# A change to a kernel

A Trainium2 kernel in raw Bass. Each change is traced through the code before it is run; then its result is given, and at the end why.

## The inputs

The reference program's inputs, by name, type and shape:

~~~text
x: float32 [4, 512, 256]
ctx_2048: float32 [4, 1601, 512]
mask_BxS2_if0: int32 [4, 1601]
L0_xattn_W_in: float32 [256, 256]
L0_xattn_b_in: float32 [256]
L0_xattn_g_res: float32 [256]
L0_xattn_g_init: float32 [512]
L0_ffn_gate_w: float32 [256, 8]
L0_ffn_w1: float32 [8, 256, 1024]
L0_ffn_w3: float32 [8, 256, 1024]
L0_ffn_w2: float32 [8, 1024, 256]
~~~

## The kernel

This version passes the check below. Parts that the changes do not touch are left out, as marked.

~~~python
import math
from contextlib import ExitStack
import numpy as np
import concourse.bass as bass
from concourse import mybir
P = 128
B, S, D = 4, 512, 256
S2, CD = 1601, 512
E, F = 8, 1024
T = B * S
TPB = S // P
PAIRS = TPB // 2
KD, KF = D // P, F // P
HALF = F // 2
EPS_LN, EPS_RMS, EPS_LOGP = 1e-5, 1e-5, 1e-3
# ... lines 16 to 26 stand in the diff
def build(nc, x, ctx, lens, w_in, b_in, g_res, g_init, gate_w, w1, w3, w2, out):
    f32, f32r, bf16 = mybir.dt.float32, mybir.dt.float32r, mybir.dt.bfloat16
    i32, u8, u32 = mybir.dt.int32, mybir.dt.uint8, mybir.dt.uint32
    ALU, ACT, AX = mybir.AluOpType, mybir.ActivationFunctionType, mybir.AxisListType
    ds = bass.ds
    logp = np.float32(-EPS_LOGP)
    dt = np.float32(-np.log(-np.expm1(logp)))
    a, c = float(np.exp(-dt)), float(np.exp(logp))
    decay = [c * a ** k for k in range(P) if c * a ** k >= float(np.finfo(np.float32).tiny)]
    stack = ExitStack()
    with stack:
        def sb(name, shape, dtype, on=stack):
            return on.enter_context(nc.sbuf_tensor(name, shape, dtype))
        def sem(name):
            return stack.enter_context(nc.semaphore(name))
        z_dram = nc.dram_tensor("z_rows", (T + P, D), f32, kind="Internal").ap()
        depool_dram = [nc.dram_tensor(f"depool_rows{b}", (S, D), f32, kind="Internal").ap() for b in range(B)]
# ... lines 44 to 49 left out
        ids_f = sb("ids_f", [P, T // P + 1], f32)
        neg_half = sb("neg_half", [P, 2 * TPB], f32)
        win = sb("win", [P, KD, D], f32)
        gres = sb("gres", [P, KD], f32)
        gate = sb("gate", [P, KD, E], f32)
        ginit = sb("ginit", [P, D], f32)
        bin_ = sb("bin", [P, D], f32)
        zeros = sb("zeros", [P, D], f32)
        UP = 2 * KD * F
        RAW = UP + KF * D
        raw = sb("raw", [P, 2, RAW], f32)
        raw_up = raw[:, :, 0:UP].rearrange("p s (m k f) -> p s m k f", m=2, k=KD)
        raw_dn = raw[:, :, UP:RAW].rearrange("p s (k d) -> p s k d", k=KF)
        raw_chunk = raw[:, :, :].rearrange("p s (m c) -> p (s m) c", m=3)
        with ExitStack() as early:
            batch = sb("batch", [P, 4, TPB, D], f32, early)
# ... lines 66 to 68 left out
            hi_idx, hi_w = (lists[:, a:a + N_LIST * v * TABLE].rearrange("p (n v c) -> p n v c", v=v, c=TABLE)
                            for a, v in ((0, 2), (N_LIST * 2 * TABLE, 3)))
        hT = sb("hT", [P, 2, 2, KF, P], f32r)
        hT_hi, hT_lo = hT[:, 0], hT[:, 1]
        gact = sb("gact", [P, F], f32)
        hmul = sb("hmul", [P, F], f32)
        dep, hp = (t[:, :].rearrange("p (j d) -> p j d", d=D) for t in (gact, hmul))
        with ExitStack() as early:
            sb("first_slot", [P, 2, RAW], f32, early)
            x_all = sb("x_all", [P, B * TPB, D], f32, early)
            ctx_sb = sb("ctx_sb", [P, 2, TPB, CD], f32, early)
            z = sb("z", [P, 2, TPB, D], f32, early)
            onehot_lo = sb("onehot_lo", [P, 2, CH, P], bf16, early)
# ... lines 82 to 84 left out
            hi_eq = early_rows[:, 0:N_LIST * TABLE].rearrange("p (n c) -> p n c", c=TABLE)
            startm = early_rows[:, N_LIST * TABLE:N_LIST * (TABLE + 2 * E)].bitcast(f32)\
# ... lines 87 to 90 left out
        dn_hi, dn_lo = (split[:, :, n, UP:RAW].rearrange("p s (k d) -> p s k d", k=KF) for n in range(2))
# ... lines 92 to 120 left out
        number = sb("number", [P, TABLE], f32)
        unused = sb("unused", [P, TABLE], f32)
# ... lines 123 to 125 left out
        idx_all = sb("idx_all", [P, TABLE], i32)
        w_all = sb("w_all", [P, TABLE], f32)
        NBC = B * CH
        with ExitStack() as early:
            ln_i = sb("ln_i", [P, B, CH], i32, early)
            ln_f = sb("ln_f", [P, 4, B, CH], f32, early)
            keep = sb("keep", [P, 4 * NBC], f32, early)
            ln_s = sb("ln_s", [P, 4, B, CH], f32, early)
            ln_c = sb("ln_c", [P, 4, NBC], i32, early)
            ln_t = sb("ln_t", [P, NBC], i32, early)
# ... lines 136 to 142 stand in the diff
        plugi = sb("plugi", [P, B * TPB], i32)
        n_i = sb("n_i", [P, E], i32)
        nblk = sb("nblk", [P, E], f32)
        cum = sb("cum", [P, E], f32)
        start = sb("start", [P, E], f32)
        stepm = sb("stepm", [P, 4, E], f32)
        steps = sb("steps", [P, 4], f32)
        low = sb("low", [P, 4], f32)
        fields = sb("fields", [P, 8], f32)
        weights = sb("weights", [P, 8], f32)
        word = sb("word", [P, 1], f32)
        table = sb("table", [1, TABLE], i32)
        blocks_i = sb("blocks_i", [1, 1], i32)
# ... lines 156 to 158 left out
        xblk = sb("xblk", [P, 2, D], f32)
        xT_hi = sb("xT_hi", [P, 2, KD, P], f32r)
        xT_lo = sb("xT_lo", [P, 2, KD, P], f32r)
        yblk = sb("yblk", [P, 2, D], f32)
        iota_i = yblk[:, 0, 0:P].bitcast(i32)
        ids_i = yblk[:, 1, 0:T // P + 1].bitcast(i32)
        bank = [stack.enter_context(nc.psum_tensor(f"bank{n}", [P, HALF], f32)) for n in range(8)]
# ... lines 166 to 172 left out
        p_idx = bank[7][:, 256:256 + 2 * TABLE]
        p_w = bank[5][:, 0:3 * TABLE]
        p_word = bank[4][0:1, 0:TABLE]
        p_win = bank[2]
        p_gate, p_lin = [bank[0], bank[2]], [bank[1], bank[3]]
        p_hT = bank[4:6]
        p_xT = bank[6][:, 0:D]
        p_y = bank[7][:, 0:D]
        names = """lens_in small_in consts keep_ready bytes_ready iota_ready wT_ready scan_ready prefix_ready
            carry_step onehot_ready count_ready bmask_ready plugmm_ready plug_ready gw_ready pad_ready
            ids_ready base_step affine_step sq_ready st1_ready mv1_ready vin_ready rs_ready nb1_ready
            hn_ready tn_ready hnT_ready hp_ready depmm_ready dep_ready hmm_ready xd_ready x1_ready
            st2_ready mv2_ready vin2_ready rs2_ready nb2_ready z_ready tz_ready zT_ready logit_mm
            logit_ready top_ready topi_ready topf_ready gap_ready egap_ready den_ready
            wts_ready oh_ready picked_ready rank_mm posf_ready posm_ready rank_ready
            lohot_ready hi_step tile_step part_step list_mm idx_step fields_ready word_ready word_mm
# ... lines 189 to 195 stand in the diff
        ctx_in = [sem(f"ctx_in{b}") for b in range(B)]
        dep_rows = [sem(f"dep_rows{b}") for b in range(B)]
# ... lines 198 to 203 stand in the diff
        def raw_load(eng, e, slot, signal, parts=(0, 1, 2)):
            for m in parts:
                to = raw_dn[:, ds(slot, 1)] if m == 2 else raw_up[:, ds(slot, 1), m]
                eng.dma_start(to, (w1, w3, w2)[m][ds(e, 1)].rearrange("o (k p) n -> p (o k) n", p=P))\
                   .then_inc(signal, 16)
        def step_word(eng, i):
            entry, top = table[0:1, ds(i, 1)], (3 << CHUNK_BIT) - 1
            if eng is nc.tensor:
                return eng.value_load(entry).with_bounds(min_val=0, max_val=top)
            return eng.value_load(entry, min_val=0, max_val=top)
        def expert(word):
            return word & (E - 1)
        def chunk_of(word):
            return (word >> CHUNK_BIT).with_bounds(min_val=0, max_val=2)
        def expert_before(word):
            return (word >> PREV_BIT) & (E - 1)
# ... lines 220 to 241 stand in the diff
        def split_lo(dve, e, raw3, m, signal="lo_ready"):
            dve.wait_ge(s["hi_ready"], e * 3 + m + 1)
            dve.tensor_tensor(split_chunk[:, ds(raw3 * 2 + m + 3, 1)], raw_chunk[:, ds(raw3 + m, 1)],
                              split_chunk[:, ds(raw3 * 2 + m, 1)].bitcast(f32), ALU.subtract)\
               .then_inc(s[signal], 1)
        @block.sync
        def _(sp):
            sp.wait_ge(s["keep_ready"], 1)
            sp.dma_start(ln_i[0:FULL, :, :], lens[:, 0:FULL * CH].rearrange("b (p c) -> p b c", c=CH))\
              .then_inc(s["lens_in"], 16)
            sp.dma_start(ln_i[FULL:FULL + 1, :, 0:S2 - FULL * CH],
                         lens[:, FULL * CH:S2].unsqueeze(0)).then_inc(s["lens_in"], 16)
            def load_ctx(b):
                sp.dma_start(ctx_sb[:, b % 2], ctx[b, 0:S, :].rearrange("(j p) d -> p j d", p=P))\
                  .then_inc(ctx_in[b], 16)
            def load_x(b):
                sp.dma_start(x_all[:, b * TPB:(b + 1) * TPB, :], x[b].rearrange("(j p) d -> p j d", p=P))\
# ... lines 259 to 261 left out
            sp.dma_start(ginit[:, :], g_init[0:D].unsqueeze(0).broadcast_to([P, D])).then_inc(s["small_in"], 16)
            sp.dma_start(bin_[:, :], b_in.unsqueeze(0).broadcast_to([P, D])).then_inc(s["small_in"], 16)
            sp.dma_start(win[:, :, :], w_in.rearrange("(k p) n -> p k n", p=P)).then_inc(s["small_in"], 16)
            with nc.allow_non_contiguous_dma(reason="256 elements"):
                sp.dma_start(gres[:, :], g_res.rearrange("(k p) -> p k", p=P)).then_inc(s["small_in"], 16)
            sp.dma_start(gate[:, :, :], gate_w.rearrange("(k p) n -> p k n", p=P)).then_inc(s["small_in"], 16)
# ... lines 268 to 271 left out
            sp.wait_ge(s["pad_ready"], 1)
            sp.dma_start(z_dram[T:T + P, :], zeros[:, :]).then_inc(s["z_rows"], 16)
            parts = [(e, m) for e in range(2) for m in range(3)]
            for k in range(B + 2):
                if k >= 2:
                    b = k - 2
                    sp.wait_ge(s["x1_ready"], PAIRS * (b + 1))
                    sp.dma_start(out[b * S:(b + 1) * S, :].rearrange("(j p) d -> p j d", p=P),
                                 x_all[:, b * TPB:(b + 1) * TPB, :]).then_inc(s["x1_rows"], 16)
                if k + 2 < B:
                    sp.wait_ge(s["hp_ready"], TPB * (k + 1))
                    sp.wait_ge(s["sq_ready"], TPB * (k + 1))
                    load_ctx(k + 2)
                if k < B:
                    sp.wait_ge(s["dep_ready"], PAIRS * (k + 1))
                    sp.dma_start(depool_dram[k].rearrange("(j p) d -> p j d", p=P), dep)\
                      .then_inc(dep_rows[k], 16)
                if k >= 2:
                    sp.wait_ge(s["z_ready"], TPB * (b + 1))
                    sp.dma_start(z_dram[b * S:(b + 1) * S, :].rearrange("(j p) d -> p j d", p=P), z[:, b % 2])\
                      .then_inc(z_out[b], 16)
                for e, m in parts[max(k - 1, 0):k] if k < B + 1 else parts[k - 1:]:
                    raw_load(sp, e, e, s["raw_ready"] if e else s["raw_first"], (m,))
            sp.wait_ge(s["lo_first"], 3)
            sp.wait_ge(s["raw_ready"], RAW_SEM)
# ... lines 297 to 303 stand in the diff
                    settle(sp)
# ... lines 305 to 311 stand in the diff
            pool.memset(tri[:, :], 1.0).then_inc(s["affine_step"], 1)
            pool.memset(decayT[:, :], 0.0).then_inc(s["affine_step"], 1)
            pool.iota(iota_i, pattern=[[1, P]], base=0, channel_multiplier=0).then_inc(s["affine_step"], 1)
            pool.iota(ids_i, pattern=[[P, T // P + 1]], base=1, channel_multiplier=1)\
                .then_inc(s["affine_step"], 1)
            pool.memset(neg_half[:, :], -0.5).then_inc(s["affine_step"], 1)
            pool.wait_ge(s["affine_step"], 6)
            pool.affine_select(out=ident[:, :], in_=ident[:, :], compare_op=ALU.not_equal, fill=1.0,
                               base=0, pattern=[[-1, P]], channel_multiplier=1).then_inc(s["consts"], 1)
            pool.affine_select(out=tri[:, :], in_=tri[:, :], compare_op=ALU.is_gt, fill=0.0,
                               base=0, pattern=[[1, P]], channel_multiplier=-1).then_inc(s["consts"], 1)
            for k, v in enumerate(decay):
                if k:
                    pool.wait_ge(s["affine_step"], 6 + k)
                pool.affine_select(out=decayT[:, :], in_=decayT[:, :], compare_op=ALU.not_equal, fill=v,
                                   base=-k, pattern=[[1, 2 * P]], channel_multiplier=-1)\
# ... lines 328 to 336 stand in the diff
            def gather(b):
                pool.wait_ge(s["plug_ready"], 1)
                pool.wait_ge(dep_rows[b], 16)
                if b >= 2:
                    pool.wait_ge(s["xd_ready"], b - 1)
                for j in range(TPB):
                    n = b * TPB + j
                    pool.indirect_dma_start(dg[:, b % 2, j, :], None, depool_dram[b][:, :],
# ... lines 345 to 363 left out
            half = slice(0, B * TPB)
            pool.tensor_tensor(hi_idx[:, half, 1, :], hi_eq[:, half, :],
                               tiles_b[:, half].unsqueeze(2).broadcast_to([P, B * TPB, TABLE]), ALU.mult)\
                .then_inc(s["tile_step"], 1)
            split_lo(pool, 0, 0, 2, "lo_first")
            def block_rows(i, q):
                pool.wait_ge(s["gidx_ready"], i + 1)
                settle(pool)
                pool.indirect_dma_start(xblk[:, q, :], None, z_dram[:, :],
# ... lines 373 to 379 stand in the diff
                                        yblk[:, q, :], None, compute_op=ALU.add).then_inc(s["added_rows"], 16)
            pool.wait_ge(s["z_rows"], 16)
            for b in range(B):
                pool.wait_ge(z_out[b], 16)
# ... lines 384 to 390 stand in the diff
            pool.wait_ge(s["x1_rows"], 16 * B)
# ... lines 392 to 410 stand in the diff
            def squares(b):
                act.wait_ge(ctx_in[b], 16)
                for j in range(TPB):
                    n = b * TPB + j
                    if n >= 2:
                        act.wait_ge(s["sq_ready"], n - 1)
                    act.activation(xblk[:, n % 2, :].bitcast(bf16), ctx_sb[:, b % 2, j, :], ACT.Square,
# ... lines 418 to 426 left out
            def transposed_first(b):
                if b >= 2:
                    act.wait_ge(s["hmm_ready"], TPB * (b - 1))
                for n in range(PAIRS):
                    act.wait_ge(s["tn_ready"], b * TPB + 2 * n + 2)
                    act.activation(pair(hnT[b % 2], n), pT[n][:, :], ACT.Copy)\
# ... lines 433 to 441 left out
            def transposed_second(b):
                if b >= 1:
                    act.wait_ge(s["logit_mm"], b)
                for n in range(PAIRS):
                    act.wait_ge(s["tz_ready"], b * TPB + 2 * n + 2)
                    act.activation(pair(zT, n), pT[n][:, :], ACT.Copy)\
# ... lines 448 to 472 left out
                    exp_gap(k - 3)
            split_hi(act, 0, 2)
            act.wait_ge(s["table_ready"], 1)
            act.wait_ge(s["x1_rows"], 16 * B)
            for b in range(B):
                act.wait_ge(z_out[b], 16)
            def xT(i, q):
# ... lines 480 to 488 stand in the diff
                   .then_inc(s[f"silu{half}_done"], 1)
            def y(i, q):
                act.wait_ge(s["y_done"], i + 1)
                act.wait_ge(s["added_rows"], OUT_INIT + 16 * (i - 1))
# ... lines 493 to 505 stand in the diff
                    raw3 = ((e + 1) & 1) * 3
                    split_hi(act, raw3, chunk_of(word))
# ... lines 508 to 526 stand in the diff
            dve.memset(keep[:, :], 1.0).then_inc(s["keep_ready"], 1)
            dve.wait_ge(s["keep_ready"], 2)
            dve.memset(keep[:, :].rearrange("p (n c) -> p n c", c=CH)[:, :, 0:1], 0.0).then_inc(s["keep_ready"], 1)
            dve.memset(zeros[:, :], 0.0).then_inc(s["pad_ready"], 1)
            dve.memset(base[:, :], 0.0).then_inc(s["base_step"], 1)
            dve.memset(ones[:, :], 1.0).then_inc(s["bf16_ready"], 1)
            dve.memset(ones_b[:, :], 1.0).then_inc(s["bf16_ready"], 1)
            dve.wait_ge(s["affine_step"], 5)
# ... lines 535 to 537 left out
            dve.tensor_scalar(iota_m8[:, :], iota_f[:, 0:TPB], -8.0, None, ALU.add).then_inc(s["iota_ready"], 1)
            for n, value in enumerate((1, 1 << PREV_BIT, F_CHUNK, F_W2, F_W3, F_LOAD, F_RUN, 1 << CHUNK_BIT)):
# ... lines 540 to 547 left out
            def lengths():
# ... lines 549 to 553 left out
                dve.tensor_tensor_scan(ln_s[:, :, :, :].rearrange("p k b c -> p (k b c)"), keep[:, :],
                                       ln_f[:, :, :, :].rearrange("p k b c -> p (k b c)"), 0.0, ALU.mult, ALU.add)\
                   .then_inc(s["scan_ready"], 1)
                dve.wait_ge(s["prefix_ready"], 1)
                dve.tensor_tensor(ln_c[:, :, :].rearrange("p k (b c) -> p (k b) c", c=CH),
                                  ln_s[:, :, :, :].rearrange("p k b c -> p (k b) c"),
                                  p_prefix.unsqueeze(2).broadcast_to([P, 4 * B, CH]), ALU.add)\
                   .then_inc(s["carry_step"], 1)
                n = 1
                for k in range(4):
# ... lines 564 to 567 left out
                    if k < 3:
# ... lines 569 to 571 left out
                        dve.tensor_tensor(ln_c[:, k + 1, :], ln_c[:, k + 1, :], ln_t[:, :], ALU.add)\
# ... lines 573 to 576 left out
                dve.scalar_tensor_tensor(low, ln_b[:, 1, :], 256.0, ln_b[:, 0, :], ALU.mult, ALU.add)\
                   .then_inc(s["carry_step"], 1)
                dve.scalar_tensor_tensor(high, ln_b[:, 3, :], 256.0, ln_b[:, 2, :], ALU.mult, ALU.add)\
# ... lines 580 to 583 left out
                dve.tensor_scalar(idx, low, float(S - 1), None, ALU.add).then_inc(s["carry_step"], 1)
# ... lines 585 to 592 left out
                dve.tensor_tensor(ok, ok0, ok1, ALU.add).then_inc(s["carry_step"], 1)
                dve.tensor_copy(low, lo_i).then_inc(s["carry_step"], 1)
                dve.wait_ge(s["carry_step"], n + 11)
                dve.scalar_tensor_tensor(hif, ok, -8.0, hi_i, ALU.mult, ALU.add).then_inc(s["carry_step"], 1)
# ... lines 597 to 611 left out
            def plugs_end():
                dve.wait_ge(s["plugmm_ready"], 1)
                dve.tensor_scalar(plugf[:, :, :].rearrange("p b j -> p (b j)"), p_plug, -1.0, 0.0, ALU.add, ALU.max)\
# ... lines 615 to 618 left out
            def stats_first(b):
# ... lines 620 to 628 left out
                dve.tensor_scalar(vin[:, 0:TPB], sumsq[:, b % 2, :], 1.0 / CD, EPS_RMS, ALU.mult, ALU.add)\
                   .then_inc(s["vin_ready"], 1)
                dve.wait_ge(s["mv1_ready"], TPB * (b + 1))
                dve.tensor_scalar(vin[:, TPB:2 * TPB], mv1[:, :, 1], 1.0 + EPS_RMS, EPS_LN * EPS_RMS,
                                  ALU.mult, ALU.add).then_inc(s["vin_ready"], 1)
            def norm_first(b):
# ... lines 635 to 644 left out
                for j in range(TPB):
                    dve.scalar_tensor_tensor(hp[:, j, :], ctx_sb[:, b % 2, j, 0:D], rs[:, b % 2, j:j + 1],
                                             ginit[:, :], ALU.mult, ALU.mult).then_inc(s["hp_ready"], 1)
            def depooled(b):
                if b >= 1:
                    dve.wait_ge(dep_rows[b - 1], 16)
                for n in range(PAIRS):
                    dve.wait_ge(s["depmm_ready"], b * TPB + 2 * n + 2)
                    dve.tensor_tensor(dep[:, 2 * n:2 * n + 2, :], pD[n][:, :].rearrange("p (j d) -> p j d", d=D),
                                      bin_[:, :].unsqueeze(1).broadcast_to([P, 2, D]), ALU.add)\
                       .then_inc(s["dep_ready"], 1)
            def second(b):
# ... lines 657 to 659 left out
                dve.tensor_tensor(flat, flat, dg[:, b % 2].rearrange("p j d -> p (j d)"), ALU.add)\
# ... lines 661 to 663 left out
                for n in range(PAIRS):
                    dve.wait_ge(s["hmm_ready"], b * TPB + 2 * n + 2)
                    dve.tensor_tensor(pair(xb, n), pair(xb, n), pH[n][:, :], ALU.add).then_inc(s["x1_ready"], 1)
# ... lines 667 to 675 left out
                dve.tensor_scalar(vin2[:, :], mv2[:, :, 1], EPS_LN, None, ALU.add).then_inc(s["vin2_ready"], 1)
# ... lines 677 to 680 left out
            def route(b):
# ... lines 682 to 689 left out
                dve.tensor_tensor(gap[:, :], top[:, :, 1], top[:, :, 0], ALU.subtract).then_inc(s["gap_ready"], 1)
# ... lines 691 to 695 left out
                tiles = slice(b * TPB, (b + 1) * TPB)
# ... lines 697 to 701 left out
                dve.tensor_tensor(picked[:, :, :], oh[:, 0, tiles], oh[:, 1, tiles], ALU.add)\
                   .then_inc(s["picked_ready"], 1)
            def places(b):
                tiles = slice(b * TPB, (b + 1) * TPB)
                dve.wait_ge(s["egap_ready"], b + 1)
                dve.tensor_scalar(den[:, :], egap[:, :], 1.0, None, ALU.add).then_inc(s["den_ready"], 1)
# ... lines 708 to 714 left out
                dve.tensor_tensor(posf[:, :, :], p_rank.rearrange("p (j e) -> p j e", e=E),
                                  base[:, :].unsqueeze(1).broadcast_to([P, TPB, E]), ALU.add)\
                   .then_inc(s["posf_ready"], 1)
                dve.wait_ge(s["posf_ready"], b + 1)
                dve.tensor_tensor(base[:, :], base[:, :], p_total, ALU.add).then_inc(s["base_step"], 1)
# ... lines 720 to 725 left out
                dve.tensor_reduce(blk[:, :, tiles], posm[:, :, :, :], AX.X, ALU.add).then_inc(s["rank_ready"], 1)
# ... lines 727 to 733 left out
            def place_rows(b):
                tiles = slice(b * TPB, (b + 1) * TPB)
# ... lines 736 to 741 left out
            def scale_win():
                dve.wait_ge(s["small_in"], 16 * 5)
                dve.wait_ge(s["wT_ready"], 1)
                for k in range(KD):
                    dve.tensor_scalar(win[:, k, :], p_win[:, k * D:(k + 1) * D], gres[:, k:k + 1], None, ALU.mult)\
# ... lines 747 to 788 left out
            count = [0]
            def tbl(ins):
                count[0] += 1
                ins.then_inc(s["tbl_step"], 1)
                dve.wait_ge(s["tbl_step"], count[0])
            dve.wait_ge(s["base_step"], 1 + B)
            dve.wait_ge(s["bf16_ready"], 14)
            tbl(dve.tensor_scalar(n_i[:, :], base[:, :], float(P - 1), None, ALU.add))
            tbl(dve.tensor_scalar(n_i[:, :], n_i[:, :], 7, None, ALU.logical_shift_right))
            tbl(dve.tensor_scalar(nblk[:, :], n_i[:, :], 1.0, None, ALU.max))
            tbl(dve.tensor_tensor_scan(cum[:, :], ones[:, 0:E], nblk[:, :], 0.0, ALU.mult, ALU.add))
            tbl(dve.tensor_tensor(start[:, :], cum[:, :], nblk[:, :], ALU.subtract))
# ... lines 801 to 804 left out
            tbl(dve.tensor_reduce(blk_v, startm, AX.X, ALU.add))
            tbl(dve.tensor_tensor(blk_v, blk_v, rank_hi[:, :, :].rearrange("p r j -> p (r j)"), ALU.add))
# ... lines 807 to 809 left out
            halves = [slice(r * B * TPB, (r + 1) * B * TPB) for r in range(2)]
            full3 = [P, B * TPB, TABLE]
            for r, half in enumerate(halves):
                dve.tensor_tensor(hi_eq[:, half, :], iota_f[:, 0:TABLE].unsqueeze(1).broadcast_to(full3),
# ... lines 814 to 816 left out
                dve.tensor_scalar(hi_idx[:, half, 0, :], hi_eq[:, half, :], ids_f[:, 0:1], None, ALU.mult)\
                   .then_inc(s["hi_step"], 1)
                if r == 1:
                    dve.tensor_tensor(hi_idx[:, half, 1, :], hi_eq[:, half, :],
                                      tiles_b[:, half].unsqueeze(2).broadcast_to(full3), ALU.mult)\
# ... lines 822 to 824 left out
            for n in range(3):
# ... lines 826 to 828 left out
                if n < 2:
                    dve.wait_ge(s["part_step"], 2 * n + 1)
                    dve.tensor_tensor(rests[n + 1], rests[n], w_parts[:, n, :], ALU.subtract)\
                       .then_inc(s["part_step"], 1)
            dve.wait_ge(s["list_mm"], 1)
            dve.tensor_copy(number[:, :], p_idx[:, 0:TABLE]).then_inc(s["idx_step"], 1)
            dve.wait_ge(s["idx_step"], 1)
            dve.scalar_tensor_tensor(number[:, :], p_idx[:, TABLE:2 * TABLE], float(P), number[:, :],
                                     ALU.mult, ALU.add).then_inc(s["idx_step"], 1)
            dve.wait_ge(s["idx_step"], 2)
            dve.scalar_tensor_tensor(unused[:, :], number[:, :], 0.0, ids_f[:, B * TPB:B * TPB + 1]
                                     .broadcast_to([P, TABLE]), ALU.is_equal, ALU.mult).then_inc(s["idx_step"], 1)
            dve.wait_ge(s["idx_step"], 3)
            dve.scalar_tensor_tensor(idx_all[:, :], number[:, :], -1.0, unused[:, :], ALU.add, ALU.add)\
# ... lines 843 to 856 stand in the diff
            dve.wait_ge(s["fields_ready"], 5)
            e_, last_, before_, e_before = (steps[:, n:n + 1] for n in range(4))
            j_, low6, low4, two_ = (low[:, n:n + 1] for n in range(4))
            f_e, f_before, f_chunk, f_w2, f_w3, f_load, f_run, f_m = (fields[:, n:n + 1] for n in range(8))
            dve.scalar_tensor_tensor(j_, at, 1.0, before_, ALU.subtract, ALU.subtract).then_inc(s["fields_ready"], 1)
            dve.tensor_scalar(f_e, e_, float(E - 1), None, ALU.min).then_inc(s["fields_ready"], 1)
            dve.tensor_scalar(f_before, e_before, float(E - 1), None, ALU.min).then_inc(s["fields_ready"], 1)
            dve.tensor_scalar(low6, e_, float(E - 2), None, ALU.is_le).then_inc(s["fields_ready"], 1)
            dve.tensor_scalar(low4, e_, float(E - 4), None, ALU.is_le).then_inc(s["fields_ready"], 1)
            dve.tensor_scalar(f_run, cum[:, E - 1:E], at, None, ALU.is_ge).then_inc(s["fields_ready"], 1)
# ... lines 867 to 872 left out
            dve.scalar_tensor_tensor(two_, j_, 2.0, f_w2, ALU.is_equal, ALU.add).then_inc(s["fields_ready"], 1)
# ... lines 874 to 878 left out
            dve.tensor_reduce(word[:, :], fields[:, :], AX.X, ALU.add).then_inc(s["word_ready"], 1)
# ... lines 880 to 887 left out
            def weights_out():
                dve.wait_ge(s["list_mm"], 2)
                dve.tensor_copy(w_all[:, :], p_w[:, 2 * TABLE:3 * TABLE]).then_inc(s["idx_ready"], 1)
                for n in (1, 0):
                    dve.wait_ge(s["idx_ready"], 3 - n)
                    dve.tensor_tensor(w_all[:, :], w_all[:, :], p_w[:, n * TABLE:(n + 1) * TABLE], ALU.add)\
                       .then_inc(s["idx_ready"], 1)
            def xT(i, q):
                dve.wait_ge(s["xThi_ready"], i + 1)
                dve.tensor_tensor(xT_lo[:, q].rearrange("p k t -> p (k t)"), p_xT,
                                  xT_hi[:, q].bitcast(f32).rearrange("p k t -> p (k t)"), ALU.subtract)\
                   .then_inc(s["xTlo_ready"], 1)
# ... lines 900 to 915 stand in the diff
            def meta(i, q):
                dve.wait_ge(s["idx_ready"], 4)
                dve.wait_ge(s["added_rows"], OUT_INIT + 16 * (i - 1))
# ... lines 919 to 935 stand in the diff
                    split_lo(dve, e + 1, raw3, chunk_of(word))
                    with dve.If(word & F_W2):
                        with dve.If(word & F_W3):
                            split_lo(dve, e + 1, raw3, 1)
                        split_lo(dve, e + 1, raw3, 2)
            dve.wait_ge(s["table_ready"], 1)
            dve.wait_ge(s["x1_rows"], 16 * B)
            for b in range(B):
                dve.wait_ge(z_out[b], 16)
            dve.wait_ge(s["lo_first"], 3)
            dve.sem_inc(s["lo_ready"], 3)
            xT(0, 0)
            next_index(2, 0, 1)
# ... lines 949 to 959 stand in the diff
                pe.wait_ge(s["consts"], 2)
                pe.wait_ge(s["scan_ready"], 1)
                pe.matmul(p_prefix, tri[:, :], ln_s[:, :, :, CH - 1].rearrange("p k b -> p (k b)"),
                          start=True, stop=True).then_inc(s["prefix_ready"], 1)
            def boundaries(b):
                pe.wait_ge(s["onehot_ready"], b + 2)
                for k in range(CH):
# ... lines 967 to 981 left out
            def transposes(src, j, signal):
                for k in range(KD):
                    mm = pe.transpose(pT[j // 2][:, (j % 2) * D + k * P:(j % 2) * D + (k + 1) * P],
                                      src[:, j, k * P:(k + 1) * P], ident[:, :])
                mm.then_inc(signal, 1)
            def first(b):
# ... lines 988 to 991 left out
                for j in range(TPB):
                    pe.wait_ge(s["hp_ready"], b * TPB + j + 1)
                    acc = pD[j // 2][:, (j % 2) * D:(j % 2 + 1) * D]
# ... lines 995 to 1005 left out
            def through_win(b):
# ... lines 1007 to 1010 left out
                for j in range(TPB):
                    pe.wait_ge(s["hnT_ready"], b * PAIRS + j // 2 + 1)
                    for k in range(KD):
                        mm = pe.matmul(pH[j // 2][:, (j % 2) * D:(j % 2 + 1) * D],
# ... lines 1015 to 1052 left out
            for k in range(KD):
                for m in range(KD):
                    mm = pe.transpose(p_win[:, k * D + m * P:k * D + (m + 1) * P], win[:, m, k * P:(k + 1) * P],
# ... lines 1056 to 1083 left out
            pe.matmul(p_word, word[:, :], ident[:, 0:TABLE], start=True, stop=True).then_inc(s["word_mm"], 1)
# ... lines 1085 to 1089 left out
            def xT(i, q, half):
                pe.wait_ge(blk_in[q], 16 * (half + 1))
                for k in range(KD):
                    mm = pe.transpose(p_xT[:, k * P:(k + 1) * P], xblk[:, q, k * P:(k + 1) * P], ident[:, :])
                mm.then_inc(s["xT_done"], 1)
            def up(slot, q, part):
                def weights(t, k):
                    return [t[:, ds(slot, 1), m, k, part * HALF:(part + 1) * HALF].rearrange("p o f -> p (o f)")
                            for m in range(2)]
                for k in range(KD):
# ... lines 1100 to 1147 stand in the diff
    import numpy as _np
    import concourse.bacc as _bacc
    from concourse import mybir as _mybir
    from concourse.bass_utils import run_bass_kernel_spmd as _run
    nc = _bacc.Bacc("TRN2", target_bir_lowering=False, num_devices=1)
    arrays, args = {}, []
    for name in _INS:
        a = _np.ascontiguousarray(inputs[name])
        arrays[f"in_{name}"] = a
        args.append(nc.dram_tensor(f"in_{name}", a.shape, _mybir.dt.from_np(a.dtype), kind="ExternalInput").ap())
    args.append(nc.dram_tensor("out_0", (T + P, D), _mybir.dt.float32, kind="ExternalOutput").ap())
    build(nc, *args)
    r = _run(nc, [arrays], core_ids=[0])
    return r.results[0]["out_0"][0:T].reshape(B, S, D)
~~~

## The check

Each version is built for the chip and then run in the instruction-level simulator with its race detector on. The run must end, and the outputs must be finite and agree with the reference within bounds. A version can fail by a data race, a semaphore race, a deadlock, NaN or inf, wrong values, a read of memory that it has not written, or a refusal by the build. The simulator fills memory that was never written with NaN and refuses most reads of bytes that still belong to an earlier tile.

## Change 1, to the kernel above

~~~diff
--- before.py
+++ after.py
@@ -16,11 +16,14 @@
 BLOCKS = (2 * T + E * (P - 1) + E - 1) // P
 assert BLOCKS == 39
 STEP_PAIRS = BLOCKS // 2
-TABLE = 1 + 2 * STEP_PAIRS + 3
+TABLE = 2 + 2 * STEP_PAIRS + 3
+Q = 32
+NQ = P // Q
+EXCHANGE = 16 * NQ * NQ
 PREV_BIT = 3
 F_CHUNK, F_W2, F_W3, F_LOAD, F_RUN = (1 << n for n in range(6, 11))
 CHUNK_BIT = 11
-OUT_INIT = 32
+OUT_INIT = 48
 CH = -(-S2 // P)
 FULL = S2 // CH
 RAW_SEM = 48
@@ -136,7 +139,10 @@
             ln_b = sb("ln_b", [P, 4, NBC], i32, early)
             ln_v = sb("ln_v", [P, 8, NBC], f32, early)
             ln_p = sb("ln_p", [P, 3, NBC], i32, early)
-        dg = sb("dg", [P, 2, TPB, D], f32)
+        with ExitStack() as early:
+            dg = sb("dg", [P, 2, TPB, D], f32, early)
+        swap_in = sb("swap_in", [P, 2, NQ, KF, Q], f32)
+        swap_out = sb("swap_out", [P, 2, NQ, KF, Q], f32)
         onehot_hi = sb("onehot_hi", [P, NBC, TPB], bf16)
         bmask = sb("bmask", [P, B, TPB], bf16)
         plugf = sb("plugf", [P, B, TPB], f32)
@@ -189,7 +195,7 @@
             blocks_ready bf16_ready idx_ready z_rows tbl_step table_ready
             raw_first raw_ready hi_ready lo_first lo_ready x1_rows added_rows
             up0_done up1_done silu0_done silu1_done h0_done h1_done th0_done th1_done
-            hT0hi_ready hT0lo_ready hT1hi_ready hT1lo_ready xT_done xThi_ready xTlo_ready
+            swap_ready hThi_ready hTlo_ready drainhi_ready drainlo_ready xT_done xThi_ready xTlo_ready
             gidx_ready meta_ready y_done y_ready settled_pool settled_sp""".split()
         s = {n: sem(n) for n in names}
         x_in = [sem(f"x_in{b}") for b in range(B)]
@@ -198,6 +204,7 @@
         dg_in = [sem(f"dg_in{b}") for b in range(B)]
         z_out = [sem(f"z_out{b}") for b in range(B)]
         blk_in = [sem(f"blk_in{q}") for q in range(2)]
+        swapped = [sem(f"swapped{q}") for q in range(2)]
         block = stack.enter_context(nc.Block())
         def pair(t, n):
             return t[:, 2 * n:2 * n + 2, :].rearrange("p j d -> p (j d)")
@@ -220,22 +227,25 @@
         def settle(eng):
             eng.sem_inc(s[f"settled_{'pool' if eng is nc.gpsimd else 'sp'}"], 1)
         def over_steps(eng, body):
-            body(0, 0, 0, step_word(eng, 0))
+            for i in range(2):
+                body(i, i, 0, step_word(eng, i))
             with eng.Fori(0, STEP_PAIRS) as pair:
-                word = step_word(eng, pair * 2 + 1)
+                word = step_word(eng, pair * 2 + 2)
                 with eng.If(word & F_RUN):
-                    body(pair * 2 + 1, 1, pair, word)
-                    word = step_word(eng, pair * 2 + 2)
+                    body(pair * 2 + 2, 0, pair + 1, word)
+                    word = step_word(eng, pair * 2 + 3)
                     with eng.If(word & F_RUN):
-                        body(pair * 2 + 2, 0, pair + 1, word)
-        def block_count(eng):
+                        body(pair * 2 + 3, 1, pair + 1, word)
+        def after(i, n):
+            return not isinstance(i, int) or i >= n
+        def blocks_less_two(eng):
             eng.wait_ge(s["blocks_ready"], 1)
-            return eng.value_load(blocks_i[:, :], min_val=E, max_val=BLOCKS)
-        def at_end(eng, blocks, drain):
-            with eng.If(blocks & 1):
-                drain(blocks - 1, 0)
-            with eng.If((blocks + 1) & 1):
-                drain(blocks - 1, 1)
+            return eng.value_load(blocks_i[:, :], min_val=E - 2, max_val=BLOCKS - 2)
+        def at_end(eng, less_two, drain):
+            with eng.If(less_two & 1):
+                drain(less_two + 1, 0)
+            with eng.If((less_two + 1) & 1):
+                drain(less_two + 1, 1)
         def split_hi(act, raw3, m):
             act.activation(split_chunk[:, ds(raw3 * 2 + m, 1)], raw_chunk[:, ds(raw3 + m, 1)], ACT.Copy)\
                .then_inc(s["hi_ready"], 1)
@@ -297,7 +307,18 @@
             sp.wait_ge(s["xT_done"], 1)
             raw_load(sp, 2, 0, s["raw_ready"])
             sp.wait_ge(s["table_ready"], 1)
+            def exchange(i, q):
+                sp.wait_ge(s["swap_ready"], 2 * (i + 1))
+                settle(sp)
+                if after(i, 2):
+                    sp.wait_ge(s["hTlo_ready"], i - 1)
+                    settle(sp)
+                for a in range(NQ):
+                    for b in range(NQ):
+                        sp.dma_start(swap_out[b * Q:(b + 1) * Q, q, a], swap_in[a * Q:(a + 1) * Q, q, b])\
+                          .then_inc(swapped[q], 16)
             def step(i, q, half, word):
+                exchange(i, q)
                 with sp.If(word & F_LOAD):
                     e = expert(word).with_bounds(min_val=0, max_val=E - 4)
                     sp.wait_ge(s["lo_ready"], e * 3 + 6)
@@ -305,7 +326,11 @@
                     sp.wait_ge(s["raw_ready"], RAW_SEM * (e + 2))
                     settle(sp)
                     raw_load(sp, e + 3, (e + 1) & 1, s["raw_ready"])
+            less_two = blocks_less_two(sp)
             over_steps(sp, step)
+            for q in range(2):
+                sp.wait_ge(swapped[q], ((less_two + 3 - q) >> 1) * EXCHANGE)
+                settle(sp)
         @block.gpsimd
         def _(pool):
             pool.memset(ident[:, :], 0.0).then_inc(s["affine_step"], 1)
@@ -328,9 +353,8 @@
                     .then_inc(s["affine_step"], 1)
             def pad_out():
                 pool.wait_ge(s["pad_ready"], 1)
-                for n in range(2):
-                    pool.dma_start(out[T + n * P // 2:T + (n + 1) * P // 2, :], zeros[0:P // 2, :])\
-                        .then_inc(s["added_rows"], OUT_INIT // 2)
+                for a, n in ((0, P // 2), (P // 2, P // 4), (P * 3 // 4, P // 4)):
+                    pool.dma_start(out[T + a:T + a + n, :], zeros[0:n, :]).then_inc(s["added_rows"], 16)
             def pow1(b):
                 pool.wait_ge(s["vin_ready"], 2 * (b + 1))
                 pool.tensor_tensor(rs[:, b % 2], vin[:, :], neg_half[:, :], ALU.pow).then_inc(s["rs_ready"], 1)
@@ -373,7 +397,7 @@
                                         bass.IndirectOffsetOnAxis(ap=gidx[:, q:q + 1], axis=0))\
                     .then_inc(blk_in[q], 16)
             def add_rows(i, q):
-                pool.wait_ge(s["y_ready"], i + 2)
+                pool.wait_ge(s["y_ready"], i + 3)
                 pool.wait_ge(s["added_rows"], OUT_INIT + 16 * i)
                 settle(pool)
                 pool.indirect_dma_start(out[:, :], bass.IndirectOffsetOnAxis(ap=itok[:, q:q + 1], axis=0),
@@ -384,7 +408,7 @@
             pool.wait_ge(s["sq_ready"], B * TPB)
             block_rows(0, 0)
             block_rows(1, 1)
-            blocks = block_count(pool)
+            less_two = blocks_less_two(pool)
             pool.wait_ge(s["table_ready"], 1)
             pool.wait_ge(s["xT_done"], 1)
             block_rows(2, 0)
@@ -392,19 +416,23 @@
             def step(i, q):
                 pool.wait_ge(s["xT_done"], i + 2)
                 block_rows(i + 3, 1 - q)
-                if not isinstance(i, int):
-                    add_rows(i - 1, 1 - q)
+                if after(i, 2):
+                    add_rows(i - 2, q)
+            def drain(i, q):
+                add_rows(i - 1, 1 - q)
+                add_rows(i, q)
             step(0, 0)
+            step(1, 1)
             with pool.Fori(0, STEP_PAIRS) as pair:
-                with pool.If(step_word(pool, pair * 2 + 1) & F_RUN):
-                    step(pair * 2 + 1, 1)
-                    with pool.If(step_word(pool, pair * 2 + 2) & F_RUN):
-                        step(pair * 2 + 2, 0)
-            at_end(pool, blocks, add_rows)
-            pool.wait_ge(s["added_rows"], OUT_INIT + blocks * 16)
+                with pool.If(step_word(pool, pair * 2 + 2) & F_RUN):
+                    step(pair * 2 + 2, 0)
+                    with pool.If(step_word(pool, pair * 2 + 3) & F_RUN):
+                        step(pair * 2 + 3, 1)
+            at_end(pool, less_two, drain)
+            pool.wait_ge(s["added_rows"], OUT_INIT + 32 + less_two * 16)
             settle(pool)
             for q in range(2):
-                pool.wait_ge(blk_in[q], ((blocks + 4 - q) >> 1) * 16)
+                pool.wait_ge(blk_in[q], ((less_two + 6 - q) >> 1) * 16)
                 settle(pool)
         @block.scalar
         def _(act):
@@ -480,9 +508,14 @@
                 act.wait_ge(s["xT_done"], i + 1)
                 act.activation(xT_hi[:, q], p_xT, ACT.Copy).then_inc(s["xThi_ready"], 1)
             def hT(i, q, half):
-                act.wait_ge(s[f"th{half}_done"], i + 1)
-                act.activation(hT_hi[:, q, half * KF // 2:(half + 1) * KF // 2], p_hT[half][:, :], ACT.Copy)\
-                   .then_inc(s[f"hT{half}hi_ready"], 1)
+                act.wait_ge(swapped[q], EXCHANGE * half)
+                act.activation(hT_hi[:, q].rearrange("p k (a t) -> p a k t", a=NQ), swap_out[:, q], ACT.Copy)\
+                   .then_inc(s["hThi_ready"], 1)
+            def hT_last(i, q, part):
+                act.wait_ge(s[f"th{part}_done"], 1)
+                ks = slice(part * KF // 2, (part + 1) * KF // 2)
+                act.activation(hT_hi[:, q, ks], p_hT[part][:, :], ACT.Copy)\
+                   .then_inc(s["drainhi_ready"], 1)
             def silu(i, half):
                 act.wait_ge(s[f"up{half}_done"], i + 1)
                 act.activation(gact[:, half * HALF:(half + 1) * HALF], p_gate[half][:, :], ACT.Silu)\
@@ -493,13 +526,13 @@
                 act.wait_ge(s["meta_ready"], i + 1)
                 act.activation(yblk[:, q, :], p_y, ACT.Copy, scale=wtok[:, q:q + 1]).then_inc(s["y_ready"], 1)
             def step(i, q, half, word):
-                later = not isinstance(i, int) or i > 0
                 silu(i, 0)
-                if later:
-                    hT(i - 1, 1 - q, 1)
                 xT(i + 1, 1 - q)
                 silu(i, 1)
-                hT(i, q, 0)
+                if after(i, 1):
+                    hT(i - 1, 1 - q, half + q)
+                if after(i, 2):
+                    y(i - 2, q)
                 with act.If(word & F_CHUNK):
                     e = expert(word)
                     act.wait_ge(s["raw_ready"], RAW_SEM * (e + 1))
@@ -508,19 +541,20 @@
                     with act.If(word & F_W2):
                         with act.If(word & F_W3):
                             split_hi(act, raw3, 1)
-                        if later:
+                        if after(i, 1):
                             act.wait_ge(s["y_done"], i)
                         split_hi(act, raw3, 2)
-                if later:
-                    y(i - 1, 1 - q)
             def drain(i, q):
-                hT(i, q, 1)
+                hT_last(i, q, 0)
+                hT_last(i, q, 1)
+                hT(i - 1, 1 - q, (i + 1) >> 1)
+                y(i - 1, 1 - q)
                 y(i, q)
-            act.sem_inc(s["y_ready"], 1)
-            blocks = block_count(act)
+            act.sem_inc(s["y_ready"], 2)
+            less_two = blocks_less_two(act)
             xT(0, 0)
             over_steps(act, step)
-            at_end(act, blocks, drain)
+            at_end(act, less_two, drain)
         @block.vector
         def _(dve):
             dve.memset(ln_i[:, :, :], 0).then_inc(s["keep_ready"], 1)
@@ -843,14 +877,14 @@
                .then_inc(s["idx_ready"], 1)
             dve.wait_ge(s["idx_ready"], 1)
             dve.tensor_copy(gidx[:, :], idx_all[:, 0:2]).then_inc(s["gidx_ready"], 2)
-            dve.tensor_copy(blocks_i[:, :], cum[0:1, E - 1:E]).then_inc(s["blocks_ready"], 1)
+            dve.tensor_scalar(blocks_i[:, :], cum[0:1, E - 1:E], -2.0, None, ALU.add).then_inc(s["blocks_ready"], 1)
             at = ids_f[:, 0:1]
             done, last_, done_blocks, done_before = (stepm[:, n, :] for n in range(4))
             dve.tensor_scalar(done, cum[:, :], at, None, ALU.is_lt).then_inc(s["fields_ready"], 1)
             dve.tensor_scalar(last_, cum[:, :], at, None, ALU.is_equal).then_inc(s["fields_ready"], 1)
             dve.scalar_tensor_tensor(done_blocks, cum[:, :], at, nblk[:, :], ALU.is_lt, ALU.mult)\
                .then_inc(s["fields_ready"], 1)
-            dve.tensor_scalar(done_before, cum[:, :], -1.0, at, ALU.subtract, ALU.is_lt)\
+            dve.tensor_scalar(done_before, cum[:, :], -2.0, at, ALU.subtract, ALU.is_lt)\
                .then_inc(s["fields_ready"], 1)
             dve.wait_ge(s["fields_ready"], 4)
             dve.tensor_reduce(steps[:, :], stepm[:, :, :], AX.X, ALU.add).then_inc(s["fields_ready"], 1)
@@ -900,16 +934,27 @@
             def h(i, part):
                 cols = slice(part * HALF, (part + 1) * HALF)
                 dve.wait_ge(s[f"silu{part}_done"], i + 1)
-                if not isinstance(i, int) or i > 0:
-                    dve.wait_ge(s[f"th{part}_done"], i)
                 dve.tensor_tensor(hmul[:, cols], gact[:, cols], p_lin[part][:, :], ALU.mult)\
                    .then_inc(s[f"h{part}_done"], 1)
-            def hT(i, q, part):
+            def turn(i, q, half, part):
+                dve.wait_ge(s[f"h{part}_done"], i + 1)
+                if after(i, 2):
+                    dve.wait_ge(swapped[q], EXCHANGE * half)
                 ks = slice(part * KF // 2, (part + 1) * KF // 2)
-                dve.wait_ge(s[f"hT{part}hi_ready"], i + 1)
+                dve.transpose(swap_in[:, q, :, ks, :].rearrange("p b k t -> p k b t"),
+                              hmul[:, part * HALF:(part + 1) * HALF].rearrange("p (k b t) -> p k b t", b=NQ, t=Q))\
+                   .then_inc(s["swap_ready"], 1)
+            def hT(i, q, signal="hTlo_ready"):
+                dve.wait_ge(s["hThi_ready"], i + 1)
+                dve.tensor_tensor(hT_lo[:, q].rearrange("p k (a t) -> p a k t", a=NQ), swap_out[:, q],
+                                  hT_hi[:, q].bitcast(f32).rearrange("p k (a t) -> p a k t", a=NQ), ALU.subtract)\
+                   .then_inc(s[signal], 1)
+            def hT_last(i, q, part):
+                dve.wait_ge(s["drainhi_ready"], part + 1)
+                ks = slice(part * KF // 2, (part + 1) * KF // 2)
                 dve.tensor_tensor(hT_lo[:, q, ks].rearrange("p k t -> p (k t)"), p_hT[part][:, :],
                                   hT_hi[:, q, ks].bitcast(f32).rearrange("p k t -> p (k t)"), ALU.subtract)\
-                   .then_inc(s[f"hT{part}lo_ready"], 1)
+                   .then_inc(s["drainlo_ready"], 1)
             def next_index(i, q, half):
                 dve.wait_ge(blk_in[q], 16 * half)
                 dve.tensor_copy(gidx[:, q:q + 1], idx_all[:, ds(i, 1)]).then_inc(s["gidx_ready"], 1)
@@ -919,17 +964,18 @@
                 dve.tensor_copy(wtok[:, q:q + 1], w_all[:, ds(i, 1)])
                 dve.tensor_copy(itok[:, q:q + 1], idx_all[:, ds(i, 1)]).then_inc(s["meta_ready"], 1)
             def step(i, q, half, word):
-                later = not isinstance(i, int) or i > 0
                 h(i, 0)
-                if later:
-                    hT(i - 1, 1 - q, 1)
-                    meta(i - 1, 1 - q)
                 xT(i + 1, 1 - q)
+                turn(i, q, half, 0)
                 next_index(i + 3, 1 - q, half + q + 1)
-                if not later:
+                if not after(i, 1):
                     weights_out()
                 h(i, 1)
-                hT(i, q, 0)
+                turn(i, q, half, 1)
+                if after(i, 1):
+                    hT(i - 1, 1 - q)
+                if after(i, 2):
+                    meta(i - 2, q)
                 with dve.If(word & F_CHUNK):
                     e = expert(word)
                     raw3 = ((e + 1) & 1) * 3
@@ -949,11 +995,14 @@
             weight_rows(0)
             weight_rows(1)
             def drain(i, q):
-                hT(i, q, 1)
+                hT_last(i, q, 0)
+                hT_last(i, q, 1)
+                hT(i - 1, 1 - q, "drainlo_ready")
+                meta(i - 1, 1 - q)
                 meta(i, q)
-            blocks = block_count(dve)
+            less_two = blocks_less_two(dve)
             over_steps(dve, step)
-            at_end(dve, blocks, drain)
+            at_end(dve, less_two, drain)
         @block.tensor
         def _(pe):
             def prefix():
@@ -1100,48 +1149,46 @@
                     mm = three((p_gate[part][:, :], p_lin[part][:, :]), xT_hi[:, q, k, :], xT_lo[:, q, k, :],
                                weights(up_hi, k), weights(up_lo, k), k == 0, k == KD - 1)
                 mm.then_inc(s[f"up{part}_done"], 1)
-            def hT(i, part):
+            def hT_last(i, part):
                 pe.wait_ge(s[f"h{part}_done"], i + 1)
                 for k in range(KF // 2):
                     f0 = (part * KF // 2 + k) * P
                     mm = pe.transpose(p_hT[part][:, k * P:(k + 1) * P], hmul[:, f0:f0 + P], ident[:, :])
                 mm.then_inc(s[f"th{part}_done"], 1)
-            def down(i, q, e, slot, by_halves=False):
-                if by_halves:
-                    pe.wait_ge(s["hT0lo_ready"], i + 1)
-                    pe.wait_ge(s["y_ready"], i + 1)
-                else:
-                    pe.wait_ge(s["hT1lo_ready"], i + 1)
+            def down(i, q, e, slot, ready, count):
+                pe.wait_ge(ready, count)
+                pe.wait_ge(s["y_ready"], i + 2)
                 pe.wait_ge(s["lo_ready"], e * 3 + 3)
                 for k in range(KF):
-                    if by_halves and k == KF // 2:
-                        pe.wait_ge(s["hT1lo_ready"], i + 1)
                     w_hi, w_lo = ([t[:, ds(slot, 1), k, :].rearrange("p o d -> p (o d)")] for t in (dn_hi, dn_lo))
                     mm = three((p_y,), hT_hi[:, q, k, :], hT_lo[:, q, k, :], w_hi, w_lo, k == 0, k == KF - 1)
                 mm.then_inc(s["y_done"], 1)
             def step(i, q, half, word):
-                later = not isinstance(i, int) or i > 0
                 slot = word & 1
                 pe.wait_ge(s["xTlo_ready"], i + 1)
                 pe.wait_ge(s["lo_ready"], expert(word) * 3 + 2)
+                if after(i, 1):
+                    pe.wait_ge(s["h0_done"], i)
                 up(slot, q, 0)
-                if not later:
+                if not after(i, 1):
                     lists(p_w, hi_w, (8, 11))
-                if later:
-                    hT(i - 1, 1)
                 xT(i + 1, 1 - q, half + q)
+                if after(i, 1):
+                    pe.wait_ge(s["h1_done"], i)
                 up(slot, q, 1)
-                hT(i, 0)
-                if later:
-                    down(i - 1, 1 - q, expert_before(word), (word >> PREV_BIT) & 1)
+                if after(i, 2):
+                    down(i - 2, q, expert_before(word), (word >> PREV_BIT) & 1, s["hTlo_ready"], i - 1)
             def drain(i, q):
-                hT(i, 1)
-                down(i, q, E - 1, (E - 1) & 1, by_halves=True)
+                hT_last(i, 0)
+                hT_last(i, 1)
+                word = step_word(pe, i + 1)
+                down(i - 1, 1 - q, expert_before(word), (word >> PREV_BIT) & 1, s["drainlo_ready"], 3)
+                down(i, q, E - 1, (E - 1) & 1, s["drainlo_ready"], 3)
             pe.wait_ge(s["table_ready"], 1)
-            blocks = block_count(pe)
+            less_two = blocks_less_two(pe)
             xT(0, 0, 0)
             over_steps(pe, step)
-            at_end(pe, blocks, drain)
+            at_end(pe, less_two, drain)
 _INS = ["x", "ctx_2048", "mask_BxS2_if0", "L0_xattn_W_in", "L0_xattn_b_in", "L0_xattn_g_res", "L0_xattn_g_init",
         "L0_ffn_gate_w", "L0_ffn_w1", "L0_ffn_w3", "L0_ffn_w2"]
 def kernel(**inputs):
~~~

### Trace

1. Hunks in order.
   - TABLE goes from 42 to 43, EXCHANGE = 16·4·4 = 256, and OUT_INIT goes from 32 to 48.
   - `dg` becomes early, and `swap_in` and `swap_out` are added.
   - Four hT semaphores give way to five, plus `swapped[2]`.
   - `over_steps` runs steps 0 and 1 statically. `at_end` takes blocks-2.
   - SP gains `exchange` and closing waits.
   - Pool: three pad DMAs, and `add_rows` lags by two.
   - ACT: `hT` reads `swap_out`, `y` lags by two, drain is rewritten.
   - DVE: `blocks_i` minus 2, `done_before` with -2, `turn`, `hT`, `hT_last`, `meta` lags by two.
   - PE: the `hT` transposes leave the steps, `h*_done` waits are added, `down` lags by two, drain is rewritten.

2. Data path. `turn` gives swap_in[32a+j, b, k, i] = hmul[32a+i, 128k+32b+j], because the DVE transposes 32×32 blocks. The DMA puts it at swap_out[32b+j, a, k, i]. The ACT view "p k (a t) -> p a k t" then yields hT[32b+j, k, 32a+i] = h[token 32a+i, feature 128k+32b+j], which is what `down` needs. Sixteen DMAs of [32, 8, 32] cover every partition and every a, so `swap_out` is wholly written before its read.

3. Legality. The operands have three free dims and start at partition 0 in SBUF. The Trainium skill's DMA page lists the 32×32 block transpose from SBUF to SBUF. DMA partitions come from dim 0 only. No GpSimd operand touches PSUM.

4. Space. `dg` is 2·4·256·4 = 8192 B and `swap_in` is 2·4·8·32·4 = 8192 B in the same place. Growth is 8 KiB for `swap_out`. The total cannot be formed, since many allocations are left out. The ln tensors (6864 B) also lie below 8192 B. The last reader of `dg` is `second(3)`. DVE then waits `x1_rows` before the steps, so the reuse is ordered.

5. TABLE. The loop makes i at most 2·18+3 = 39, and `ds(i+3)` reaches 42, inside 43. `p_idx` ends at 256+86 = 342 columns and `p_w` at 129, each within a bank. Odd bf16 offsets remain element-aligned. The `startm` bitcast begins at element 1376, a multiple of 4 bytes. Sizes of `lists` and `early_rows` are left out.

6. Loop counts. F_RUN holds for index p < blocks, and blocks is at least 8, so steps 0 and 1 always exist. Blocks odd gives less_two odd and last index less_two+1 even, so q=0 is right. Gathers number blocks+3: `(less_two+6-q)>>1` equals (blocks+4-q)>>1, correct for both q.

7. Exchange counts.
   - Step 1 (q=1, half=0): ACT `hT(0,0,1)` waits swapped[0] ≥ 256.
   - Step 2 (q=0, half=1): `hT(1,1,1)` waits swapped[1] ≥ 256, and `turn(2,0,1,·)` waits swapped[0] ≥ 256.
   - Step 7 (q=1, half=3): `hT(6,0,4)` waits 1024 for blocks 0, 2, 4 and 6.
   - Drain with i=38: (39)>>1 = 19 for block 37, the nineteenth odd block.
   - SP's end: (40)>>1 = 20 and (39)>>1 = 19.
   
   All match.

8. Can exchange(i) overwrite `swap_out` still in use, or can its increments fill an older wait? SP waits hTlo_ready ≥ i-1, meaning block i-2 was read by DVE, and by ACT before that through `hThi_ready`. DVE's own `swapped` wait comes before `swap_ready` 2(i+1). Every wait asks for a full total, so DMA completion order does not matter. This closes.

9. hT reuse. ACT `hT(i-1)` overwrites block i-3. `y(i-3)` in step i-1 waited y_done ≥ i-2, which is that block's `down`. In drain, `hT_last(i,q)` overwrites block i-2. It waits `th*_done`, which PE raises after `down(i-2)`, and matmuls complete in program order. The first write, in step 1, may lie over old `lists`. It follows `swap_ready`, which follows `weights_out` waiting for list_mm ≥ 2. The early layout itself is left out.

10. hmul, gact and PSUM. The removed th waits guarded PE reads of hmul; PE now reads it only in drain, after the last `h`. `turn` waits `h*_done`, so the read after write on DVE has its semaphore. `up` waits h0_done/h1_done ≥ i before banks 0–3 are rewritten, which also orders gact. `p_xT` is guarded by xTlo_ready ≥ i+1. `p_y` is guarded by y_ready ≥ (i-2)+2, which includes y(i-3). Banks 4 and 5 are free of other users by the drain.

11. Does `act.wait_ge(s["y_done"], i)` in the F_W2 branch hang, now that PE step i reaches only y_done = i-1? It needs `down(i-1)` in PE step i+1.
    - xTlo_ready i+2 comes from step i's early `xT`.
    - h0_done and h1_done ≥ i+1 come from DVE step i, before its splits.
    - If block i+1 belongs to the next expert, lo_ready needs chunks 0 and 1, which ACT splits before this wait.
    - `down(i-1)` needs hTlo_ready ≥ i, given by DVE before its splits, and y_ready ≥ i+1 = 2+(i-1), given by ACT's `y(i-2)` before its splits.
    - `xT(i+2)` needs the gather issued by Pool in step i-1.
    
    For i=1 with single-block experts, `down(0)` finds y_ready 2 and hTlo 1. The last expert is excluded by `low6`. SP's lo_ready wait stands after exchange(i), and none of this needs exchange(i+1). No cycle.

12. Weight slots. Two-block lag: with F_W2 in the first block of e, y_done ≥ i covers the last `down` of e-1. With chunk 2 at j=2, that last block is i-3, and `y(i-2)` already waited y_done ≥ i-1. `done_before` is cum+2 < at, the expert of block i-2. Drain's word i+1 gives that of block i-1. The raw reload still waits for the lo splits.

13. Output side. `y_ready` starts at 2; `add_rows(i)` waits i+3. meta and y wait OUT_INIT+16(i-1), which is add_rows(i-2), the prior user of that q. For i=0 this is 32 of the 48 that the three pad DMAs add; `add_rows(0)` waits the full 48. The former count had the same slack, and nothing is consumed on it. The final value 48+32+16·less_two is right.

14. Drain. drainhi reaches 2. drainlo reaches 2+1 = 3, and both `down`s wait for 3. hThi_ready reaches i, as `hT(i-1)` requires. ACT does y(i-1) before y(i), so PE's `down(i)` wait of i+2 is met. Pool adds in the same order.

15. Weighing. No certain fault remains. Unseen risks are the SBUF total and the early layout. The riskiest new access is exchange(i) writing `swap_out`, closed by `sp.wait_ge(s["hTlo_ready"], i - 1)`; the riskiest wait is y_done ≥ i, closed in step 11. The forecast is that the version passes.

Verdict before the run: it passes the check (chance of passing: 80 in 100).

### Result

The version failed with a data race.

~~~text
RaceCondition: Single-core race (core 0)
READ(hT) without proper synchronization with prior op WRITE(hT) which is Activation instruction #278, but this READ is only synchronized with Activation instructions through #277.
Prior Instruction I-1515 : ACT Activation wait:S[swapped1]>=R[Activation_tmp_1512] out=[dt.float32r@hT_set+1024:[[4096, 128], [32, 4], [128, 8], [1, 32]]] in=[dt.float32@swap_out_set+1024:[[2048, 128], [1, 1024]], 0, 1, 0] func=ActivationFunctionType.Copy  update:S[hThi_ready]++1
Current Instruction I-2835 : DVE TensorTensor wait:S[hThi_ready]>=R[DVE_tmp_2832] out=[dt.float32r@hT_set+3072:[[4096, 128], [32, 4], [128, 8], [1, 32]]] in=[dt.float32@swap_out_set+1024:[[2048, 128], [1, 1024]], dt.float32@hT_set+1024:[[4096, 128], [32, 4], [128, 8], [1, 32]]] op=AluOpType.subtract  update:S[drainlo_ready]++1
~~~

## Trying a fix

ACT #278 and the DVE subtract touch `hT` at +1024, the high half of slot 1. Their semaphores, `swapped1` and `drainlo_ready`, mark both as the drains' `hT(i - 1, 1 - q, ...)` with q = 0. But `over_steps` runs through last block i, and step i already calls `hT(i - 1, 1 - q)` on both engines. Those steps raise `hThi_ready` i times, for blocks 0 to i-1. The drain's repeat makes i+1, while DVE waits for only i, met before #278. The change added this repeat. A larger count would leave ACT's rewrite unordered against DVE's read in step i, as the `th*_done` waits do not cover it. The repeat must go on both engines, and `down(i - 1)` must wait `hTlo_ready` ≥ i, `down(i)` two `drainlo_ready` increments.

~~~diff
--- before.py
+++ after.py
@@ -548,5 +548,4 @@
                 hT_last(i, q, 0)
                 hT_last(i, q, 1)
-                hT(i - 1, 1 - q, (i + 1) >> 1)
                 y(i - 1, 1 - q)
                 y(i, q)
@@ -998,5 +997,4 @@
                 hT_last(i, q, 0)
                 hT_last(i, q, 1)
-                hT(i - 1, 1 - q, "drainlo_ready")
                 meta(i - 1, 1 - q)
                 meta(i, q)
@@ -1183,6 +1181,6 @@
                 hT_last(i, 1)
                 word = step_word(pe, i + 1)
-                down(i - 1, 1 - q, expert_before(word), (word >> PREV_BIT) & 1, s["drainlo_ready"], 3)
-                down(i, q, E - 1, (E - 1) & 1, s["drainlo_ready"], 3)
+                down(i - 1, 1 - q, expert_before(word), (word >> PREV_BIT) & 1, s["hTlo_ready"], i)
+                down(i, q, E - 1, (E - 1) & 1, s["drainlo_ready"], 2)
             pe.wait_ge(s["table_ready"], 1)
             less_two = blocks_less_two(pe)
~~~

Block i-1 is split once, in step i, and `hTlo_ready` ends at exactly i. The two `hT_last` calls bring `drainlo_ready` to 2, so both PE waits can be met, and nothing rewrites slot 1-q afterwards. No memory is added. The remaining risk is in what the stop hid: the two last `down` calls, the word at i+1, the last scatters and the values. Their counts agree on paper. Chance of passing: 82 in 100.

The patched version passed the check.

The run confirms the repair of all three hunks together; no hunk was run alone, and the patched version was not run on a chip. It cures the fault: the second write is gone. It gives up no overlap and no part of the exchange, and leaves only the unused argument `signal`. One reading is too strong: `swapped1` does not mark a drain, since a loop step's ACT `hT` with `1 - q` = 1 waits on it too. The case against a larger count was also wrong. The `th*_done` waits alone do not cover DVE's read in step i, but ACT's `y(i - 2, q)` in that step waits for `meta_ready` ≥ i-1, and DVE raises that in `meta(i - 2, q)`, after its `hT(i - 1, 1 - q)`. So ACT's rewrite in the drain was already ordered after that read, and a drain wait for `hThi_ready` ≥ i+1 would have ordered the reported pair as well (not run). Taking the repeat out was not the only repair; it also removes a split that had already been done.

## Why change 1 failed

The rule comes from the code and the message: a wait covers the increments that it counts, not a later one. Before the change the drain's `hT(i, q, 1)` was the only split of that half of block i, so `s[f"hT{part}hi_ready"], i + 1` counted every write so far.

Harm on a chip is unlikely (not run). `swap_out[:, 1 - q]` is unchanged, as exchange i writes slot q, so the rewrite stores the same bytes.

The trace in hindsight. Step 14 went wrong: "hThi_ready reaches i, as `hT(i-1)` requires". The count was correct before the drain, but ACT's third drain call makes it i+1. It was assumed that this call was the only one for block i-1, and that a met wait covers the write just before the read.

Step 9 said "ACT `hT(i-1)` overwrites block i-3". In drain it overwrites block i-1 itself.

Step 7 held the clue. Its drain wait of 19 for block 37 equals the wait that step 38 makes (q=0, half=19) for the same block. Listing the `hT` calls of step 38 and of `drain(38, 0)` would have shown block 37 split twice, with 38 awaited and 39 increments made.

Step 5 is loose too: the table word is read at up to 39, but F_RUN lets the body run only to 38, so the column index reaches 41.

Steps 8, 10 and 11 hold on recount.

To carry over. When a software pipeline is deepened and its drain rewritten, list for each block which stage the last step has already done. A stage repeated in the drain rewrites its buffer, while a wait computed from the block number still counts only the first write.
